# A change to a kernel

A Trainium2 kernel in raw Bass. Each change is traced through the code before it is run; then its result is given, and at the end why.

## The inputs

From the reference program:

~~~python
kernel_name = 'mk_early_fusion_d1_tok_img768_r4_a693d9'
~~~

The reference program's inputs, by name, type and shape:

~~~text
x: float32 [64, 12, 224, 224]
txt: float32 [64, 32, 192]
L0_tok_channel_weights: float32 [12, 192]
L0_attn_norm_scale: float32 [192]
L0_attn_norm_bias: float32 [192]
L0_attn_W_attn: float32 [192, 576]
L0_attn_b_attn: float32 [576]
L0_attn_W_proj: float32 [192, 192]
L0_attn_b_proj: float32 [192]
L0_attn_sinks: float32 [12]
L0_attn_rezero: float32 [1]
L0_ffn_gate_w: float32 [8, 192]
L0_ffn_w13: float32 [8, 1024, 192]
L0_ffn_w2: float32 [8, 192, 512]
L0_ffn_norm_w: float32 [8, 192]
~~~

## The kernel

This version passes the check below. Parts that the changes do not touch are left out, as marked.

~~~python
import math
from contextlib import ExitStack
import numpy as np
import concourse.bass as bass
from concourse import mybir
IMG, PATCH, CH = 224, 16, 12
SIDE = IMG // PATCH
HALF = PATCH // 2
GRP = 4
NG = CH // GRP
XP = GRP * SIDE * 2
XF = HALF * IMG
D = 192
HEADS, HD = 12, 16
PAIRS = HEADS // 2
TXT = 32
T = SIDE * SIDE + TXT
TT = T // 2
IMG1 = SIDE * SIDE - TT
C = D // 2
C1 = C + 1
E, TOPK, HID = 8, 2, 512
NEG = -1e30
FAR = 1 << 20
RW = 204
COL_W, COL_ID = D, D + E
LN_EPS, RMS_EPS = 1e-5, 1e-6
SUB = 4
ROWS = TT * SUB
def capacity(tokens):
    return int(math.ceil(1.25 * TOPK * tokens / E))
# ... lines 32 to 58 left out
    filler = np.zeros((TT, 2, 2, RW), np.uint32)
    for par in range(2):
# ... lines 61 to 77 left out
CONST_NAMES = ["cos", "sin", "ident", "mask_q0", "mask_q1", "mask_k", "sel", "split", "small",
               "before", "patch", "filler"]
class Batch:
    def __init__(self, half, par, lag=0):
        self.par = (par - lag) % 2
        self.half = half + (par - lag) // 2
        self.b = 2 * half + (par - lag)
    def ago(self, n):
        return Batch(self.half, self.par, n)
def wait(eng, sem, value):
    if not (isinstance(value, int) and value <= 0):
        eng.wait_ge(sem, value)
def hold(eng, sem, value, held):
    if not (isinstance(value, int) and value <= 0):
        eng.wait_ge(sem, value)
        eng.sem_inc(held, 1)
def build(nc, x, txt, chan_w, norm_scale, norm_bias, w_attn, b_attn, w_proj, b_proj, sinks,
          rezero, gate_t, w13_t, w2_t, norm_w_t, const, out):
    fp32, fp32r, bf16 = mybir.dt.float32, mybir.dt.float32r, mybir.dt.bfloat16
    u32 = mybir.dt.uint32
    ALU, ACT, AX = mybir.AluOpType, mybir.ActivationFunctionType, mybir.AxisListType
    B = x.shape[0]
    TOKENS = B * T
    CAP = capacity(TOKENS)
    SLOTS = E * CAP
    FILLS = CAP // T
    TILES = CAP // ROWS
    assert FILLS * T == CAP and TILES * ROWS == CAP and TILES % 2 == 0 and B % 2 == 0
    assert CAP % (2 * T) == 0
    moe_rows = nc.dram_tensor("moe_rows", [SLOTS + ROWS, RW], fp32).ap()
    ctx = ExitStack()
    with ctx:
        def sb(name, shape, dt=fp32):
            return ctx.enter_context(nc.sbuf_tensor(name, shape, dt))
        def sem(name):
            return ctx.enter_context(nc.semaphore(name))
        bank = [ctx.enter_context(nc.psum_tensor(f"bank{i}", [128, 512], fp32)) for i in range(8)]
# ... lines 115 to 125 left out
        before = sb("before", [TT, TT], bf16)
        ones = sb("ones", [TT, TT], bf16)
        patch = sb("patch", [XP, SIDE])
        filler = sb("filler", [TT, 2, 2, RW], u32)
# ... lines 130 to 197 left out
        taken = 0
        def view(parts, a, b):
            nonlocal taken
            taken += a * b
            assert taken <= 2 * NG * XF
            return arena[0:parts, taken - a * b:taken].rearrange("p (a b) -> p a b", a=a)
        w_raw = view(128, 2, 2 * HID)
        xr = [view(TT, SUB, RW) for _ in range(2)]
        z = view(TT, SUB, 256)
        act_g = view(128, 2, ROWS)
        hid = view(128, 4, ROWS)
        y = view(TT, SUB, D)
        ys = [view(TT, SUB, D) for _ in range(2)]
        nw = sb("nw", [128, 2])
        w_hi = [sb(f"w_hi{i}", [128, 2, 2 * HID], fp32r) for i in range(2)]
        w_lo = [sb(f"w_lo{i}", [128, 2, 2 * HID], fp32r) for i in range(2)]
        w_dn = [prob[:, 4 * D * i:4 * D * (i + 1)].rearrange("p (j n) -> p j n", j=4) for i in range(2)]
        sq = prob[0:TT, 8 * D:(8 + SUB) * D].rearrange("p (s n) -> p s n", s=SUB)
        ssum = sb("ssum", [TT, SUB])
        rms = sb("rms", [TT, SUB])
        rms2 = sb("rms2", [TT, SUB])
        za_hi = sb("za_hi", [128, ROWS], fp32r)
        za_lo = sb("za_lo", [128, ROWS], fp32r)
        zb_hi = sb("zb_hi", [128, ROWS], fp32r)
        zb = sb("zb", [128, ROWS], fp32r)
        w_slot = sb("w_slot", [TT, SUB])
        who = [sb(f"who{i}", [TT, SUB], u32) for i in range(2)]
        loaded = sem("loaded")
        staged = sem("staged")
        unstaged = sem("unstaged")
        cleared = sem("cleared")
        prepared = sem("prepared")
# ... lines 230 to 232 left out
        held = sem("held")
# ... lines 234 to 239 left out
        spare_set = sem("spare_set")
# ... lines 241 to 276 left out
        w_loaded = sem("w_loaded")
        w_rounded = sem("w_rounded")
        w_split = sem("w_split")
        rows_loaded = [sem(f"rows_loaded{i}") for i in range(2)]
        squared, rms_sum, rms_made, z_scaled, z_made = (sem(n) for n in ("squared", "rms_sum", "rms_made", "z_scaled", "z_made"))
        za_turned, zb_turned = sem("za_turned"), sem("zb_turned")
        za_rounded, zb_rounded = sem("za_rounded"), sem("zb_rounded")
        za_split, zb_split = sem("za_split"), sem("zb_split")
        gate_up = [sem(f"gate_up{j}") for j in range(4)]
        silued = sem("silued")
        hid_made = [sem(f"hid_made{j}") for j in range(4)]
        down = sem("down")
        y_added, y_weighted = sem("y_added"), sem("y_weighted")
        added = [sem(f"added{i}") for i in range(2)]
        N_SMALL = 21
        MASKS = 5
        def setup_sync(sp):
            for dst, src in (
                (cos[:, :, :], const["cos"]), (sin[:, :, :], const["sin"]), (ident[:, :], const["ident"]),
# ... lines 296 to 304 left out
            ):
                with nc.allow_non_contiguous_dma(reason="columns of a few vectors"):
                    sp.dma_start(dst, src).then_inc(loaded, 16)
            for g in range(NG):
                sp.dma_start(chan[:, g, :], chan_w[GRP * g:GRP * (g + 1), :].unsqueeze(1)
                             .to_broadcast([GRP, SIDE * 2, D])).then_inc(loaded, 16)
            sp.wait_ge(cleared, 1)
            sp.dma_start(w_out[0:C, :, :], w_proj.rearrange("(c p) n -> p c n", p=C)).then_inc(loaded, 16)
# ... lines 313 to 316 left out
            for n, (name, parts, width) in enumerate((("mask_q0", TT, 4 * TT), ("mask_q1", TT, 2 * T),
# ... lines 318 to 321 left out
                if len(src.shape) == 3:
                    src = src.rearrange("p a b -> p (a b)")
                sp.dma_start(staging[0:parts, 0:width], src).then_inc(staged, 16)
            sp.wait_ge(loaded, 16 * N_SMALL)
            sp.dma_start(out[TOKENS:TOKENS + ROWS, :].rearrange("(p s) n -> p s n", s=SUB),
                         filler[:, 0, 0, 0:D].bitcast(fp32).unsqueeze(1).to_broadcast([TT, SUB, D])
                         ).then_inc(spare_set, 16)
            sp.dma_start(moe_rows[SLOTS:SLOTS + ROWS, :].rearrange("(a p s) n -> p a (s n)", p=TT, s=2),
                         filler[:, 0:ROWS // T, :, :].bitcast(fp32).rearrange("p a s n -> p a (s n)")
                         ).then_inc(spare_set, 16)
            sp.wait_ge(folded, 1)
            sp.dma_start(w_qkv[C:C1, 1, :], b_fold[:, :]).then_inc(bias_placed, 16)
        x_img = x.rearrange("b (g c) (q r) w -> b (c q) g (r w)", g=NG, r=HALF)
        out_b = out[0:TOKENS, :].rearrange("(b t p) n -> b p t n", t=2, p=TT)
        rows_e = moe_rows[0:SLOTS, :].rearrange("(e f p s) n -> f p e (s n)", e=E, p=TT, s=2)
        def load_image(sp, at):
            wait(sp, x_pooled, NG * (at.b - 1))
            sp.dma_start(xin[at.par][:, :, :], x_img[at.b, :, :, :]).then_inc(x_loaded[at.par], 16)
        def load_text(sp, at):
            wait(sp, ln1_done, at.b - 1)
            wait(sp, h_kept, at.b - 1)
            sp.dma_start(h[at.par][IMG1:TT, 1, :], txt[at.b, :, :]).then_inc(txt_loaded[at.par], 16)
        def fill_slots(sp, at):
            wait(sp, filled[at.par], 16 * at.half)
            sp.dma_start(rows_e[at.b, :, :, :],
                         filler[:, at.par, :, :].bitcast(fp32).rearrange("p s n -> p (s n)")
                         .unsqueeze(1).to_broadcast([TT, E, 2 * RW])).then_inc(filled[at.par], 16)
        def store_h2(sp, at):
            sp.wait_ge(h2_made, at.b + 1)
            sp.dma_start(out_b[at.b, :, :, :], h2[at.par][:, :, :]).then_inc(h2_stored[at.par], 16)
        def setup_vector(dve):
            n = 0
            def done(ins):
                nonlocal n
                n += 1
                ins.then_inc(step0, 1)
            nc.vector.memset(sink_key[:, :], 0.0)
            nc.vector.memset(minus_half[:, :], -0.5)
            nc.vector.memset(w_out[:, :, :], 0.0).then_inc(cleared, 1)
            for tile in (w_qkv[C:C1, :, :], k_t[:, :, :, :].bitcast(fp32), q_t[:, :, :].bitcast(fp32),
                         shift[:, :, :], seen[:, :], val[0][:, :, :, :], val[1][:, :, :, :], row[0][:, :, :],
                         row[1][:, :, :]):
                nc.vector.memset(tile, 0.0)
            done(nc.vector.memset(ones[:, :], 1.0))
            dve.wait_ge(step0, n)
            for tile in (xn[:, :, :, C:C1], yn[:, :, :, C:C1], shift[:, :, 2 * HEADS:2 * HEADS + 2],
                         val[0][:, :, :, HD:HD + 1], val[1][:, :, :, HD:HD + 1]):
                nc.vector.memset(tile, 1.0)
            dve.wait_ge(loaded, 16 * N_SMALL)
            for k, (dst, parts, width) in enumerate((
                    (mask_q0[:, :, :], TT, 4 * TT), (mask_q1[:, :, :], TT, 2 * T), (mask_k[:, :, :], TT, 4 * TT),
                    (sel[:, :, :], 128, HEADS * (TT + 1)), (before[:, :], TT, TT))):
                dve.wait_ge(staged, 16 * (k + 1))
                src = staging[0:parts, 0:width]
                if len(dst.shape) == 3:
                    src = src.rearrange("p (a b) -> p a b", a=dst.shape[1])
                nc.vector.tensor_copy(dst, src).then_inc(unstaged, 1)
            nc.vector.tensor_copy(ident_r[:, :], ident[:, :])
            nc.vector.tensor_scalar(sink_tok[:, :], sink_tok[:, :], 4.0, None, ALU.mult)
            done(nc.vector.tensor_scalar(sink_ones[:, :], sink_key[:, :], 4.0, None, ALU.mult))
            nc.vector.tensor_copy(token[:, :], small[0:TT, 2 * E:2 * E + 2])
            dve.wait_ge(step0, n)
            done(nc.vector.tensor_copy(sink_hi[:, :], sink_ones[:, :]))
            dve.wait_ge(step0, n)
            done(nc.vector.scalar_tensor_tensor(out=sink_ones[:, :], in0=sink_hi[:, :].bitcast(fp32), scalar=split[:, 3:4],
                                                in1=sink_ones[:, :], op0=ALU.mult, op1=ALU.add))
            dve.wait_ge(step0, n)
            dve.wait_ge(unstaged, 4)
            sink_col = staging[:, 0:HEADS]
            dve.wait_ge(unstaged, 5)
            done(nc.vector.tensor_copy(sink_col, sel[:, :, TT:TT + 1].bitcast(fp32).rearrange("p a b -> p (a b)")))
            dve.wait_ge(step0, n)
            sink_at = sel[:, :, TT:TT + 1].rearrange("p a b -> p (a b)")
            done(nc.vector.tensor_tensor(sink_at, sink_ones[:, :], sink_col, ALU.add))
            dve.wait_ge(fold_done, 1)
            nc.vector.tensor_tensor(b_fold[:, 0:288], bank[0][0:1, 0:288], b_row[:, 0:288], ALU.add)
            nc.vector.tensor_tensor(b_fold[:, 288:576], bank[1][0:1, 0:288], b_row[:, 288:576],
                                    ALU.add).then_inc(folded, 1)
            for c in range(2):
                nc.vector.tensor_scalar(w_qkv[0:C, c, :], w_qkv[0:C, c, :], scale_col[:, c:c + 1], None, ALU.mult)
            nc.vector.tensor_scalar(w_out[:, :, :], w_out[:, :, :], rez[:, 0:1], None,
                                    ALU.mult).then_inc(prepared, 1)
            dve.wait_ge(prepared, 1)
            dve.wait_ge(step0, n)
        def setup_tensor(pe):
            pe.wait_ge(loaded, 16 * N_SMALL)
            for half in range(2):
                for c in range(2):
                    last = nc.tensor.matmul(bank[half][0:1, 0:288], bias_col[:, c:c + 1],
                                            w_qkv[0:C, c, 288 * half:288 * (half + 1)],
                                            start=(c == 0), stop=(c == 1))
            last.then_inc(fold_done, 1)
            pe.wait_ge(prepared, 1)
            pe.wait_ge(bias_placed, 16)
        TURNS = (0, 3, 1, 4, 2, 5)
        def pool_image(dve, at, g):
            if g == 0:
                dve.wait_ge(x_loaded[at.par], 16 * (at.half + 1))
                wait(dve, x_spread, at.b - 1)
            ins = nc.vector.tensor_reduce(
                pooled[at.par][:, g, :], xin[at.par][:, g, :].rearrange("p (r j c) -> p j r c", r=HALF, c=PATCH),
                AX.XY, ALU.add)
            ins.then_inc(x_pooled, 1)
        def norm1_stats(dve, at):
# ... lines 426 to 436 left out
            nc.vector.tensor_scalar(var1[:, :], mv1[:, :, 1:2].rearrange("p a b -> p (a b)"), LN_EPS, None,
                                    ALU.add).then_inc(ln1_step, 1)
        def norm1_apply(dve, at):
            n = at.b + 1
            dve.wait_ge(ln1_step, 4 * n)
            wait(dve, xn_turned, n - 1)
            for t in range(2):
                ins = nc.vector.tensor_scalar(xn[:, t, :, 0:C], h[at.par][:, t, :].rearrange("p (c k) -> p c k", c=2),
                                              mv1[:, t, 0:1], rstd1[:, t:t + 1], ALU.subtract, ALU.mult)
            ins.then_inc(ln1_done, 1)
        def rotate(dve, at, t):
            n = at.b + 1
            dve.wait_ge(qk_made[t], n)
            wait(dve, qk_rotated[t], 2 * at.b)
            src = bank[6 + t][0:TT, 0:2 * D]
            nc.vector.tensor_tensor(rot_c[:, t, :].rearrange("p (a k) -> p a k", k=8), src.rearrange("p (a k) -> p a k", k=8),
                                    cos[:, t, :].unsqueeze(1).to_broadcast([TT, 48, 8]), ALU.mult)
            nc.vector.tensor_tensor(rot_s[:, t, :].rearrange("p (a k) -> p a k", k=16), src.rearrange("p (a k) -> p a k", k=16),
                                    sin[:, t, :].unsqueeze(1).to_broadcast([TT, 24, 16]), ALU.mult).then_inc(qk_read[t], 1)
        def split_qk(dve, at, r):
            dve.wait_ge(qk_rounded, 6 * at.b + r + 1)
# ... lines 458 to 475 left out
        def max_scores(dve, at, k):
# ... lines 477 to 482 left out
            else:
                kk = k - 3
                dst, src = top[:, 1, 2 * kk:2 * kk + 2], bank[(k + 2) % 4][0:TT, 0:2 * T].rearrange("p (a n) -> p a n", a=2)
            nc.vector.tensor_reduce(dst, src, AX.X, ALU.max).then_inc(maxed[k], 1)
        def make_shift(dve, at):
            n = at.b + 1
# ... lines 489 to 496 left out
        def split_shift(dve, at):
            dve.wait_ge(shift_rounded, at.b + 1)
            nc.vector.scalar_tensor_tensor(out=shift_t[:, :], in0=shift_hi[:, :].bitcast(fp32), scalar=split[:, 2:3],
                                           in1=bank[5][:, 0:T], op0=ALU.mult, op1=ALU.add).then_inc(shift_ready, 1)
        def normalize(dve, at, t):
            n = at.b + 1
            dve.wait_ge(y_turned[t], n)
            src = bank[4 + t][0:TT, 0:3 * 128].rearrange("p (a k) -> p a k", k=32)
            nc.vector.reciprocal(rden[:, t, :], src[:, :, HD:HD + 1].rearrange("p a b -> p (a b)")).then_inc(den_ready, 1)
            dve.wait_ge(den_ready, 2 * at.b + t + 1)
            if t == 0:
# ... lines 508 to 512 left out
        def residual(dve, at):
            n = at.b + 1
            dve.wait_ge(projected, n)
            dve.wait_ge(h_kept, n)
            wait(dve, h2_stored[at.par], 16 * at.half)
            nc.vector.tensor_tensor(h2[at.par][:, :, :], bank[5][0:TT, 0:2 * D].rearrange("p (t n) -> p t n", t=2),
                                    h_keep[:, :, :], ALU.add).then_inc(h2_made, 1)
        def norm2_stats(dve, at):
            n = at.b + 1
# ... lines 522 to 530 left out
            nc.vector.tensor_scalar(var2[:, :], mv2[:, :, 1:2].rearrange("p a b -> p (a b)"), LN_EPS, None,
                                    ALU.add).then_inc(ln2_step, 1)
        def norm2_apply(dve, at):
            n = at.b + 1
            dve.wait_ge(ln2_step, 4 * n)
            wait(dve, scattered[at.par], 64 * at.half)
            for t in range(2):
                ins = nc.vector.tensor_scalar(row[at.par][:, t, 0:D], h2[at.par][:, t, :], mv2[:, t, 0:1], rstd2[:, t:t + 1],
                                              ALU.subtract, ALU.mult)
            ins.then_inc(ln2_done, 1)
        def choose(dve, at):
# ... lines 542 to 560 left out
            wait(dve, seen_counted, at.b)
            nc.vector.tensor_tensor(hot_sum[:, :, :], hot[:, :, 0, :], hot[:, :, 1, :], ALU.add).then_inc(hots_summed, 1)
        def weigh(dve, at):
            n = at.b + 1
# ... lines 565 to 602 left out
        def spread_patches(pool, at):
            wait(pool, h_summed, at.b)
            for g in range(NG):
                pool.wait_ge(x_pooled, NG * at.b + g + 1)
                ins = nc.gpsimd.tensor_tensor(spread[:, g, :].rearrange("p (i j) -> p i j", j=SIDE),
                                              pooled[at.par][:, g, :].unsqueeze(1).to_broadcast([XP, SIDE, SIDE]),
                                              patch[:, :].unsqueeze(2).to_broadcast([XP, SIDE, SIDE]), ALU.mult)
            ins.then_inc(x_spread, 1)
        def inverse_std(pool, at, var, rstd, ln_step):
            pool.wait_ge(ln_step, 4 * at.b + 3)
            nc.gpsimd.tensor_tensor(rstd[:, :], var[:, :], minus_half[:, 0:2], ALU.pow).then_inc(ln_step, 1)
# ... lines 614 to 624 left out
        def copy_h(act, at):
            n = at.b + 1
            act.wait_ge(h_summed, n)
            wait(act, ln1_done, at.b - 1)
            wait(act, h_kept, at.b - 1)
            nc.scalar.activation(h[at.par][:, 0, :], bank[6][0:TT, 0:D], ACT.Copy)
            nc.scalar.activation(h[at.par][0:IMG1, 1, :], bank[6][0:IMG1, D:2 * D], ACT.Copy).then_inc(h_copied, 1)
        def keep_h(act, at):
            act.wait_ge(h_copied, at.b + 1)
            act.wait_ge(txt_loaded[at.par], 16 * (at.half + 1))
            wait(act, h2_made, at.b)
            nc.scalar.activation(h_keep[:, :, :], h[at.par][:, :, :], ACT.Copy).then_inc(h_kept, 1)
        def copy_xn(act, at):
            act.wait_ge(xn_turned, at.b + 1)
            wait(act, v_made, at.b)
            nc.scalar.activation(xn_t[:, :, :], bank[7][0:C1, 0:2 * T].rearrange("p (c n) -> p c n", c=2),
                                 ACT.Copy).then_inc(xn_ready, 1)
        def copy_v(act, at):
            act.wait_ge(v_made, at.b + 1)
            wait(act, attended[2], at.b - 1)
            nc.scalar.activation(val[at.par][0:TT, :, :, 0:HD].rearrange("p t a k -> p (t a) k"),
                                 bank[6][0:TT, 0:2 * D].rearrange("p (a k) -> p a k", k=HD), ACT.Copy).then_inc(v_ready, 1)
        def round_qk(act, at, r):
            n = at.b + 1
            act.wait_ge(qk_turned[r], n)
            if r >= 2:
                act.wait_ge(qk_split[r - 2], n)
            else:
                wait(act, qk_split[r + 4], at.b)
            nc.scalar.activation(rounded[r % 2][:, :], bank[r % 4][:, 0:4 * TT], ACT.Copy).then_inc(qk_rounded, 1)
        def round_shift(act, at):
            act.wait_ge(shift_turned, at.b + 1)
            wait(act, shift_ready, at.b)
            nc.scalar.activation(shift_hi[:, :], bank[5][:, 0:T], ACT.Copy).then_inc(shift_rounded, 1)
# ... lines 659 to 671 left out
        def copy_y(act, at):
            act.wait_ge(attended[2], at.b + 1)
            wait(act, y_turned[1], at.b)
            nc.scalar.activation(y_t[:, 0:2, :], bank[4][:, 0:2 * T].rearrange("p (a n) -> p a n", a=2), ACT.Copy)
            nc.scalar.activation(y_t[:, 2, :], bank[5][:, 0:T], ACT.Copy).then_inc(y_copied, 1)
        def copy_yn(act, at):
            act.wait_ge(yn_turned, at.b + 1)
            wait(act, projected, at.b)
            nc.scalar.activation(yn_t[:, :, :], bank[4][0:C1, 0:2 * T].rearrange("p (c n) -> p c n", c=2),
                                 ACT.Copy).then_inc(yn_ready, 1)
        def copy_xf(act, at):
            act.wait_ge(xf_turned, at.b + 1)
            wait(act, gated, at.b)
            nc.scalar.activation(xf_t[:, :, :], bank[4][0:C, 0:2 * T].rearrange("p (c n) -> p c n", c=2),
                                 ACT.Copy).then_inc(xf_ready, 1)
        def exp_gap(act, at):
            act.wait_ge(gaps_made, at.b + 1)
            wait(act, weights_made, at.b)
            nc.scalar.activation(gexp[:, :], gap[:, :], ACT.Exp).then_inc(gate_exp, 1)
# ... lines 691 to 700 left out
        def turn_xn(pe, at):
            n = at.b + 1
            pe.wait_ge(ln1_done, n)
            wait(pe, qk_read[1], at.b)
            for c in range(2):
                for t in range(2):
                    ins = nc.tensor.transpose(bank[7][0:C1, T * c + TT * t:T * c + TT * (t + 1)], xn[:, t, c, :], ident[0:TT, 0:TT])
            ins.then_inc(xn_turned, 1)
        def make_qk(pe, at, t):
            n = at.b + 1
            pe.wait_ge(xn_ready, n)
            for c in range(2):
                ins = nc.tensor.matmul(bank[6 + t][0:TT, 0:2 * D], xn_t[:, c, TT * t:TT * (t + 1)], w_qkv[:, c, 0:2 * D],
                                       start=(c == 0), stop=(c == 1))
            ins.then_inc(qk_made[t], 1)
        def make_v(pe, at):
            n = at.b + 1
            pe.wait_ge(qk_read[0], n)
            for t in range(2):
                for c in range(2):
                    ins = nc.tensor.matmul(bank[6][0:TT, D * t:D * (t + 1)], xn_t[:, c, TT * t:TT * (t + 1)],
                                           w_qkv[:, c, 2 * D:3 * D], start=(c == 0), stop=(c == 1))
            ins.then_inc(v_made, 1)
# ... lines 724 to 762 left out
        def turn_shift(pe, at):
            n = at.b + 1
            pe.wait_ge(shift_made, n)
            wait(pe, h2_made, at.b)
            for t in range(2):
                ins = nc.tensor.transpose(bank[5][:, TT * t:TT * (t + 1)], shift[:, t, :], ident[0:TT, 0:TT])
            ins.then_inc(shift_turned, 1)
# ... lines 770 to 810 left out
        def after(at, n=1):
            return min(at.b + 1 + n, B) if isinstance(at.b, int) else at.b + 1 + n
        def turn_y(pe, at, t):
            n = at.b + 1
            if t == 0:
                pe.wait_ge(y_copied, n)
            for g in range(3):
                ins = nc.tensor.transpose(bank[4 + t][0:TT, 128 * g:128 * (g + 1)], y_t[:, g, TT * t:TT * (t + 1)], ident[:, :])
            ins.then_inc(y_turned[t], 1)
        def turn_yn(pe, at):
            n = at.b + 1
            pe.wait_ge(y_normed, 2 * n)
            for c in range(2):
                for t in range(2):
                    ins = nc.tensor.transpose(bank[4][0:C1, T * c + TT * t:T * c + TT * (t + 1)], yn[:, t, c, :], ident[0:TT, 0:TT])
            ins.then_inc(yn_turned, 1)
        def project(pe, at):
            n = at.b + 1
            pe.wait_ge(yn_ready, n)
            for t in range(2):
                for c in range(2):
                    ins = nc.tensor.matmul(bank[5][0:TT, D * t:D * (t + 1)], yn_t[:, c, TT * t:TT * (t + 1)], w_out[:, c, :],
                                           start=(c == 0), stop=(c == 1))
            ins.then_inc(projected, 1)
        def turn_xf(pe, at):
            n = at.b + 1
            pe.wait_ge(ln2_done, n)
            for c in range(2):
                for t in range(2):
                    ins = nc.tensor.transpose(bank[4][0:C, T * c + TT * t:T * c + TT * (t + 1)], row[at.par][:, t, C * c:C * (c + 1)],
                                              ident[0:TT, 0:TT])
            ins.then_inc(xf_turned, 1)
        def gate_logits(pe, at):
            n = at.b + 1
            pe.wait_ge(xf_ready, n)
            pe.wait_ge(shift_ready, after(at))
            for t in range(2):
                for c in range(2):
                    ins = nc.tensor.matmul(bank[5][0:TT, E * t:E * (t + 1)], xf_t[:, c, TT * t:TT * (t + 1)], gate[:, c, :],
                                           start=(c == 0), stop=(c == 1))
            ins.then_inc(gated, 1)
# ... lines 852 to 1004 left out
        PEEL = 6
        def steps(eng, step):
            def one(half, par, known):
                i = 2 * half + par if known else None
                step(eng, *(Batch(half, par, lag) if not known or 0 <= i - lag < B else None for lag in range(4)))
            for i in range(PEEL):
                one(i // 2, i % 2, True)
            with eng.Fori(PEEL // 2, B // 2) as half:
                one(half, 0, False)
                one(half, 1, False)
            for i in range(B, B + 3):
                one(i // 2, i % 2, True)
        def pass1_sync(sp):
            def one(half, par, fill, known=None):
                p, a, z = (Batch(half, par, lag) if known is None or 0 <= known - lag < B else None for lag in (0, 1, 3))
                if p:
                    load_image(sp, p)
                if a:
                    load_text(sp, a)
                if fill:
                    fill_slots(sp, p)
                if z:
                    store_h2(sp, z)
            for i in range(PEEL):
                one(i // 2, i % 2, i < FILLS, i)
            with sp.Fori(PEEL // 2, FILLS // 2) as half:
                one(half, 0, True)
                one(half, 1, True)
            with sp.Fori(FILLS // 2, B // 2) as half:
                one(half, 0, False)
                one(half, 1, False)
            for i in range(B, B + 3):
                one(i // 2, i % 2, False, i)
# ... lines 1038 to 1061 left out
        def scatter_waits(pool, z, fill):
            if fill or (fill is None and z.b < FILLS):
                pool.wait_ge(filled[z.par], 16 * (z.half + 1))
            else:
                pool.wait_ge(filled[z.par], 16 * (FILLS // 2))
            scatter_rows(pool, z)
        def scatter_rows(pool, at):
            pool.wait_ge(row_whole, at.b + 1)
            hold(pool, routed, at.b + 1, held)
            for t in range(2):
                for k in range(TOPK):
                    nc.gpsimd.indirect_dma_start(
                        out=moe_rows[0:SLOTS, :],
                        out_offset=bass.IndirectOffsetOnAxis(ap=slot[at.par][:, 2 * t + k:2 * t + k + 1], axis=0),
                        in_=row[at.par][:, t, :], in_offset=None, bounds_check=SLOTS - 1, oob_is_err=False,
                    ).then_inc(scattered[at.par], 16)
        rows_n = moe_rows.rearrange("(n p s) w -> n p s w", p=TT, s=SUB)
        def load_expert(sp, e):
            sp.wait_ge(w_split, e) if not isinstance(e, int) or e else None
            if not isinstance(e, int) or e:
                sp.wait_ge(down, TILES * (e - 1)) if not isinstance(e, int) or e > 1 else None
            for dst, src in ((w_raw[:, 0, :], w13_t[e, 0:128, :]), (w_raw[0:64, 1, :], w13_t[e, 128:D, :]),
                             (w_raw[64:128, 1, :], w13_t[e, 128:D, :]),
                             (nw[:, 0:1], norm_w_t[e, 0:128, :]), (nw[0:64, 1:2], norm_w_t[e, 128:D, :]),
                             (nw[64:128, 1:2], norm_w_t[e, 128:D, :])):
                sp.dma_start(dst, src).then_inc(w_loaded, 16)
        def load_down(sp, e, par):
            sp.dma_start(w_dn[par][:, :, :], w2_t[e, :, :].rearrange("(j p) n -> p j n", p=128)).then_inc(w_loaded, 16)
        def load_rows(sp, n, par, pair):
            wait(sp, y_weighted, n - 1)
            wait(sp, z_made, n - 1)
            sp.dma_start(xr[par][:, :, :], rows_n[n, :, :, :]).then_inc(rows_loaded[par], 16)
        def round_expert(act, e, par):
            act.wait_ge(w_loaded, 112 * (e + 1))
            wait(act, down, TILES * (e - 1))
            for c in range(2):
                ins = nc.scalar.activation(w_hi[par][:, c, :], w_raw[:, c, :], ACT.Copy, scale=nw[:, c:c + 1])
            ins.then_inc(w_rounded, 1)
        def split_expert(dve, e, par):
            dve.wait_ge(w_rounded, e + 1)
            for c in range(2):
                ins = nc.vector.scalar_tensor_tensor(out=w_lo[par][:, c, :], in0=w_raw[:, c, :], scalar=nw[:, c:c + 1],
                                                     in1=w_hi[par][:, c, :].bitcast(fp32), op0=ALU.mult, op1=ALU.subtract)
            ins.then_inc(w_split, 1)
        def square_rows(act, n, par, pair):
            act.wait_ge(rows_loaded[par], 16 * (pair + 1))
            wait(act, rms_sum, n)
            for s in range(SUB):
                ins = nc.scalar.activation(sq[:, s, :], xr[par][:, s, 0:D], ACT.Square, accum_out=ssum[:, s:s + 1])
            ins.then_inc(squared, 1)
        def make_z(dve, n, par):
            dve.wait_ge(squared, n + 1)
            nc.vector.tensor_scalar(rms[:, :], ssum[:, :], 1.0 / D, RMS_EPS / 4.0, ALU.mult, ALU.add).then_inc(rms_sum, 1)
            dve.wait_ge(rms_made, n + 1)
            wait(dve, zb_turned, n)
            for s in range(SUB):
                ins = nc.vector.tensor_scalar(z[:, s, 0:D], xr[par][:, s, 0:D], rms2[:, s:s + 1], None, ALU.mult)
            ins.then_inc(z_scaled, 1)
            dve.wait_ge(z_scaled, n + 1)
            nc.vector.tensor_copy(z[:, :, D:256], z[:, :, 128:D]).then_inc(z_made, 1)
        def turn_z(pe, n):
            pe.wait_ge(z_made, n + 1)
            wait(pe, za_split, n)
            wait(pe, zb_split, n)
            for s in range(SUB):
                ins = nc.tensor.transpose(bank[4][:, TT * s:TT * (s + 1)], z[:, s, 0:128], ident[0:TT, 0:TT])
            ins.then_inc(za_turned, 1)
            for s in range(SUB):
                ins = nc.tensor.transpose(bank[5][:, TT * s:TT * (s + 1)], z[:, s, 128:256], ident[0:TT, 0:TT])
            ins.then_inc(zb_turned, 1)
        def round_z(act, n):
            act.wait_ge(za_turned, n + 1)
            nc.scalar.activation(za_hi[:, :], bank[4][:, 0:ROWS], ACT.Copy).then_inc(za_rounded, 1)
            act.wait_ge(zb_turned, n + 1)
            nc.scalar.activation(zb_hi[:, :], bank[5][:, 0:ROWS], ACT.Copy).then_inc(zb_rounded, 1)
        def split_z(dve, n):
            dve.wait_ge(za_rounded, n + 1)
            nc.vector.tensor_tensor(za_lo[:, :], bank[4][:, 0:ROWS], za_hi[:, :].bitcast(fp32), ALU.subtract).then_inc(za_split, 1)
            dve.wait_ge(zb_rounded, n + 1)
            nc.vector.tensor_copy(zb[0:64, :], zb_hi[0:64, :].bitcast(fp32))
            nc.vector.tensor_tensor(zb[64:128, :], bank[5][64:128, 0:ROWS], zb_hi[64:128, :].bitcast(fp32),
                                    ALU.subtract).then_inc(zb_split, 1)
        def expert_up(pe, n, e_par, j):
            if j == 0:
                pe.wait_ge(za_split, n + 1)
# ... lines 1147 to 1160 left out
            ins.then_inc(gate_up[j], 1)
        def silu(act, n, j):
            act.wait_ge(gate_up[j], n + 1)
            if j >= 2:
                act.wait_ge(hid_made[j - 2], n + 1)
            else:
                wait(act, hid_made[j + 2], n)
            nc.scalar.activation(act_g[:, j % 2, :], bank[2 * (j % 2)][:, 0:ROWS], ACT.Silu).then_inc(silued, 1)
        def make_hid(dve, n, j):
            dve.wait_ge(silued, 4 * n + j + 1)
            if j == 0:
                wait(dve, down, n)
            nc.vector.tensor_tensor(hid[:, j, :], bank[2 * (j % 2) + 1][:, 0:ROWS], act_g[:, j % 2, :], ALU.mult).then_inc(hid_made[j], 1)
        def expert_down(pe, n, e_par):
            wait(pe, y_added, n)
            for j in range(4):
                pe.wait_ge(hid_made[j], n + 1)
                for s in range(SUB):
                    ins = nc.tensor.matmul(bank[6 + s // 2][0:TT, D * (s % 2):D * (s % 2 + 1)], hid[:, j, TT * s:TT * (s + 1)],
                                           w_dn[e_par][:, j, :], start=(j == 0 and s % 2 == 0), stop=(j == 3),
                                           skip_group_check=True)
            ins.then_inc(down, 1)
        def weigh_rows(dve, n, par, pair, e):
            dve.wait_ge(down, n + 1)
            wait(dve, added[par], 16 * SUB * pair)
            for s in range(0, SUB, 2):
                ins = nc.vector.tensor_tensor(y[:, s:s + 2, :], bank[6 + s // 2][0:TT, 0:2 * D].rearrange("p (s n) -> p s n", s=2),
                                              xr[par][:, s:s + 2, 0:D], ALU.add)
            nc.vector.tensor_copy(w_slot[:, :].unsqueeze(2), xr[par][:, :, bass.ds(COL_W + e, 1)])
            nc.vector.tensor_copy(who[par][:, :].unsqueeze(2), xr[par][:, :, COL_ID:COL_ID + 1].bitcast(u32)).then_inc(y_added, 1)
            dve.wait_ge(y_added, n + 1)
            for s in range(SUB):
                ins = nc.vector.tensor_scalar(ys[par][:, s, :], y[:, s, :], w_slot[:, s:s + 1], None, ALU.mult)
            ins.then_inc(y_weighted, 1)
        def inverse_rms(pool, n):
            pool.wait_ge(rms_sum, n + 1)
            nc.gpsimd.tensor_tensor(rms2[:, :], rms[:, :], minus_half[:, 0:SUB], ALU.pow).then_inc(rms_made, 1)
        def add_rows(pool, n, par, pair):
            pool.wait_ge(y_weighted, n + 1)
            if par:
                hold(pool, added[0], 16 * SUB * (pair + 1), held)
            else:
                hold(pool, added[1], 16 * SUB * pair, held)
            for s in range(SUB):
                nc.gpsimd.indirect_dma_start(
                    out=out[:, :], out_offset=bass.IndirectOffsetOnAxis(ap=who[par][:, s:s + 1], axis=0),
                    in_=ys[par][:, s, :], in_offset=None, bounds_check=TOKENS + ROWS - 1, oob_is_err=True,
                    compute_op=ALU.add).then_inc(added[par], 16)
        PT = TILES // 2
        def over_tiles(eng, tile, between=None):
            def expert(e, e_par):
                def pair_of(k):
                    pair = e * PT + k
                    for par in range(2):
                        tile(2 * pair + par, e, e_par, par, pair)
                pair_of(0)
                if between:
                    between(e + 1, 1 - e_par)
                with eng.Fori(1, PT) as k:
                    pair_of(k)
            expert(0, 0)
            expert(1, 1)
            with eng.Fori(1, E // 2) as e2:
                expert(2 * e2, 0)
                expert(2 * e2 + 1, 1)
        def ahead(n, par, pair):
            return n + 1, 1 - par, pair + par
        block = ctx.enter_context(nc.Block())
        @block.sync
        def _(sp):
            setup_sync(sp)
            pass1_sync(sp)
            sp.wait_ge(x_pooled, NG * B)
            sp.wait_ge(attended[2], B)
            load_expert(sp, 0)
            load_down(sp, 0, 0)
            for par in range(2):
                sp.wait_ge(scattered[par], 64 * (B // 2))
            load_rows(sp, 0, 0, 0)
            def tile(n, e, e_par, par, pair):
                n1, par1, pair1 = ahead(n, par, pair)
                sp.wait_ge(z_made, n)
                sp.wait_ge(y_weighted, n)
                sp.dma_start(xr[par1][:, :, :], rows_n[n1, :, :, :]).then_inc(rows_loaded[par1], 16)
            def between(e, par):
                hold(sp, w_split, e, held)
                hold(sp, down, TILES * (e - 1), held)
                for dst, src in ((w_raw[:, 0, :], w13_t[e, 0:128, :]), (w_raw[0:64, 1, :], w13_t[e, 128:D, :]),
                                 (w_raw[64:128, 1, :], w13_t[e, 128:D, :]),
                                 (nw[:, 0:1], norm_w_t[e, 0:128, :]), (nw[0:64, 1:2], norm_w_t[e, 128:D, :]),
                                 (nw[64:128, 1:2], norm_w_t[e, 128:D, :]),
                                 (w_dn[par][:, :, :], w2_t[e, :, :].rearrange("(j p) n -> p j n", p=128))):
                    sp.dma_start(dst, src).then_inc(w_loaded, 16)
            over_tiles(sp, tile, between)
        @block.gpsimd
        def _(pool):
            pool.wait_ge(prepared, 1)
            pass1_gpsimd(pool)
            for par in range(2):
                pool.wait_ge(h2_stored[par], 16 * (B // 2))
            pool.wait_ge(spare_set, 32)
            inverse_rms(pool, 0)
            def tile(n, e, e_par, par, pair):
                inverse_rms(pool, n + 1)
                add_rows(pool, n, par, pair)
            over_tiles(pool, tile)
            for par in range(2):
                pool.wait_ge(added[par], 16 * SUB * E * PT)
        @block.vector
        def _(dve):
            setup_vector(dve)
            steps(dve, step_vector)
            split_expert(dve, 0, 0)
            make_z(dve, 0, 0)
            split_z(dve, 0)
            def tile(n, e, e_par, par, pair):
                n1, par1, pair1 = ahead(n, par, pair)
                make_hid(dve, n, 0)
                make_hid(dve, n, 1)
                make_z(dve, n1, par1)
                make_hid(dve, n, 2)
                make_hid(dve, n, 3)
                split_z(dve, n1)
                weigh_rows(dve, n, par, pair, e)
            over_tiles(dve, tile, lambda e, par: split_expert(dve, e, par))
        @block.scalar
        def _(act):
            act.wait_ge(prepared, 1)
            steps(act, step_scalar)
            round_expert(act, 0, 0)
            square_rows(act, 0, 0, 0)
            round_z(act, 0)
            def tile(n, e, e_par, par, pair):
                n1, par1, pair1 = ahead(n, par, pair)
                silu(act, n, 0)
                silu(act, n, 1)
                square_rows(act, n1, par1, pair1)
                silu(act, n, 2)
                silu(act, n, 3)
                round_z(act, n1)
            over_tiles(act, tile, lambda e, par: round_expert(act, e, par))
        @block.tensor
        def _(pe):
            setup_tensor(pe)
            steps(pe, step_tensor)
            pe.wait_ge(w_split, 1)
            turn_z(pe, 0)
            def tile(n, e, e_par, par, pair):
                if par == 0:
                    pe.wait_ge(w_split, e + 1)
                for j in range(4):
                    expert_up(pe, n, e_par, j)
                turn_z(pe, n + 1)
                expert_down(pe, n, e_par)
            over_tiles(pe, tile)
def kernel(**inputs):
    import concourse.bacc as bacc
    from concourse.bass_utils import run_bass_kernel_spmd
    def host(name):
        return np.asarray(inputs[name])
# ... lines 1321 to 1339 left out
    for name, a in list(arrays.items()) + [("const_" + k, v) for k, v in fixed.items()]:
        a = np.ascontiguousarray(a)
        feeds[f"in_{name}"] = a
        aps[name] = nc.dram_tensor(f"in_{name}", a.shape, mybir.dt.from_np(a.dtype), kind="ExternalInput").ap()
    out = nc.dram_tensor("out", [tokens + ROWS, D], mybir.dt.float32, kind="ExternalOutput").ap()
# ... lines 1345 to 1348 left out
~~~

## The check

Each version is built for the chip and then run in the instruction-level simulator with its race detector on. The run must end, and the outputs must be finite and agree with the reference within bounds. A version can fail by a data race, a semaphore race, a deadlock, NaN or inf, wrong values, a read of memory that it has not written, or a refusal by the build. The simulator fills memory that was never written with NaN and refuses most reads of bytes that still belong to an earlier tile. The race detector takes semaphore waits and drains, with what follows from them, as order. Queue order serves between TensorE's matmuls and transposes, except in the row-tile case below; on another engine it does not order a compute instruction's write after an earlier compute instruction's read, whatever the distance. It also counts as data races, when nothing orders them, two engines on one PSUM bank and 32-partition quadrant, reads included; two matmuls from different row tiles of one tiling mode into one bank and quadrant; and two Pool instructions in which different Q7 cores both read or both write the same 16 partitions, the cores being counted from each operand's start partition. A wait on an engine's compute instruction covers its earlier compute instructions. Most reads of SBUF or PSUM bytes last written under another tensor's name are refused, padding included.

## Change 1, to the kernel above

~~~diff
--- before.py
+++ after.py
@@ -104,7 +104,7 @@
     TILES = CAP // ROWS
     assert FILLS * T == CAP and TILES * ROWS == CAP and TILES % 2 == 0 and B % 2 == 0
     assert CAP % (2 * T) == 0
-    moe_rows = nc.dram_tensor("moe_rows", [SLOTS + ROWS, RW], fp32).ap()
+    moe_rows = nc.dram_tensor("moe_rows", [SLOTS + 2 * ROWS, RW], fp32).ap()
     ctx = ExitStack()
     with ctx:
         def sb(name, shape, dt=fp32):
@@ -206,7 +206,7 @@
         z = view(TT, SUB, 256)
         act_g = view(128, 2, ROWS)
         hid = view(128, 4, ROWS)
-        y = view(TT, SUB, D)
+        xw = view(TT, SUB, D)
         ys = [view(TT, SUB, D) for _ in range(2)]
         nw = sb("nw", [128, 2])
         w_hi = [sb(f"w_hi{i}", [128, 2, 2 * HID], fp32r) for i in range(2)]
@@ -220,7 +220,7 @@
         za_lo = sb("za_lo", [128, ROWS], fp32r)
         zb_hi = sb("zb_hi", [128, ROWS], fp32r)
         zb = sb("zb", [128, ROWS], fp32r)
-        w_slot = sb("w_slot", [TT, SUB])
+        w_slot = [sb(f"w_slot{i}", [TT, SUB]) for i in range(2)]
         who = [sb(f"who{i}", [TT, SUB], u32) for i in range(2)]
         loaded = sem("loaded")
         staged = sem("staged")
@@ -286,7 +286,7 @@
         silued = sem("silued")
         hid_made = [sem(f"hid_made{j}") for j in range(4)]
         down = sem("down")
-        y_added, y_weighted = sem("y_added"), sem("y_weighted")
+        numbered, x_weighted, y_weighted = sem("numbered"), sem("x_weighted"), sem("y_weighted")
         added = [sem(f"added{i}") for i in range(2)]
         N_SMALL = 21
         MASKS = 5
@@ -326,9 +326,9 @@
             sp.dma_start(out[TOKENS:TOKENS + ROWS, :].rearrange("(p s) n -> p s n", s=SUB),
                          filler[:, 0, 0, 0:D].bitcast(fp32).unsqueeze(1).to_broadcast([TT, SUB, D])
                          ).then_inc(spare_set, 16)
-            sp.dma_start(moe_rows[SLOTS:SLOTS + ROWS, :].rearrange("(a p s) n -> p a (s n)", p=TT, s=2),
-                         filler[:, 0:ROWS // T, :, :].bitcast(fp32).rearrange("p a s n -> p a (s n)")
-                         ).then_inc(spare_set, 16)
+            sp.dma_start(moe_rows[SLOTS:SLOTS + 2 * ROWS, :].rearrange("(a p s) n -> p a (s n)", p=TT, s=2),
+                         filler[:, 0, :, :].bitcast(fp32).rearrange("p s n -> p (s n)").unsqueeze(1)
+                         .to_broadcast([TT, 2 * ROWS // T, 2 * RW])).then_inc(spare_set, 16)
             sp.wait_ge(folded, 1)
             sp.dma_start(w_qkv[C:C1, 1, :], b_fold[:, :]).then_inc(bias_placed, 16)
         x_img = x.rearrange("b (g c) (q r) w -> b (c q) g (r w)", g=NG, r=HALF)
@@ -1076,20 +1076,14 @@
                         in_=row[at.par][:, t, :], in_offset=None, bounds_check=SLOTS - 1, oob_is_err=False,
                     ).then_inc(scattered[at.par], 16)
         rows_n = moe_rows.rearrange("(n p s) w -> n p s w", p=TT, s=SUB)
-        def load_expert(sp, e):
-            sp.wait_ge(w_split, e) if not isinstance(e, int) or e else None
-            if not isinstance(e, int) or e:
-                sp.wait_ge(down, TILES * (e - 1)) if not isinstance(e, int) or e > 1 else None
+        def load_expert(sp, e, par):
             for dst, src in ((w_raw[:, 0, :], w13_t[e, 0:128, :]), (w_raw[0:64, 1, :], w13_t[e, 128:D, :]),
                              (w_raw[64:128, 1, :], w13_t[e, 128:D, :]),
                              (nw[:, 0:1], norm_w_t[e, 0:128, :]), (nw[0:64, 1:2], norm_w_t[e, 128:D, :]),
-                             (nw[64:128, 1:2], norm_w_t[e, 128:D, :])):
+                             (nw[64:128, 1:2], norm_w_t[e, 128:D, :]),
+                             (w_dn[par][:, :, :], w2_t[e, :, :].rearrange("(j p) n -> p j n", p=128))):
                 sp.dma_start(dst, src).then_inc(w_loaded, 16)
-        def load_down(sp, e, par):
-            sp.dma_start(w_dn[par][:, :, :], w2_t[e, :, :].rearrange("(j p) n -> p j n", p=128)).then_inc(w_loaded, 16)
-        def load_rows(sp, n, par, pair):
-            wait(sp, y_weighted, n - 1)
-            wait(sp, z_made, n - 1)
+        def load_rows(sp, n, par):
             sp.dma_start(xr[par][:, :, :], rows_n[n, :, :, :]).then_inc(rows_loaded[par], 16)
         def round_expert(act, e, par):
             act.wait_ge(w_loaded, 112 * (e + 1))
@@ -1110,8 +1104,6 @@
                 ins = nc.scalar.activation(sq[:, s, :], xr[par][:, s, 0:D], ACT.Square, accum_out=ssum[:, s:s + 1])
             ins.then_inc(squared, 1)
         def make_z(dve, n, par):
-            dve.wait_ge(squared, n + 1)
-            nc.vector.tensor_scalar(rms[:, :], ssum[:, :], 1.0 / D, RMS_EPS / 4.0, ALU.mult, ALU.add).then_inc(rms_sum, 1)
             dve.wait_ge(rms_made, n + 1)
             wait(dve, zb_turned, n)
             for s in range(SUB):
@@ -1119,6 +1111,21 @@
             ins.then_inc(z_scaled, 1)
             dve.wait_ge(z_scaled, n + 1)
             nc.vector.tensor_copy(z[:, :, D:256], z[:, :, 128:D]).then_inc(z_made, 1)
+        def mean_square(dve, n, par, e):
+            dve.wait_ge(squared, n + 1)
+            nc.vector.tensor_copy(w_slot[par][:, :].unsqueeze(2), xr[par][:, :, bass.ds(COL_W + e, 1)])
+            nc.vector.tensor_scalar(rms[:, :], ssum[:, :], 1.0 / D, RMS_EPS / 4.0, ALU.mult, ALU.add).then_inc(rms_sum, 1)
+        def take_numbers(dve, n, par, pair):
+            dve.wait_ge(rows_loaded[par], 16 * (pair + 1))
+            wait(dve, added[par], 16 * SUB * pair)
+            nc.vector.tensor_copy(who[par][:, :].unsqueeze(2),
+                                  xr[par][:, :, COL_ID:COL_ID + 1].bitcast(u32)).then_inc(numbered, 1)
+        def weigh_x(act, n, par):
+            act.wait_ge(rms_sum, n + 1)
+            wait(act, y_weighted, n)
+            for s in range(SUB):
+                ins = nc.scalar.activation(xw[:, s, :], xr[par][:, s, 0:D], ACT.Copy, scale=w_slot[par][:, s:s + 1])
+            ins.then_inc(x_weighted, 1)
         def turn_z(pe, n):
             pe.wait_ge(z_made, n + 1)
             wait(pe, za_split, n)
@@ -1172,7 +1179,7 @@
                 wait(dve, down, n)
             nc.vector.tensor_tensor(hid[:, j, :], bank[2 * (j % 2) + 1][:, 0:ROWS], act_g[:, j % 2, :], ALU.mult).then_inc(hid_made[j], 1)
         def expert_down(pe, n, e_par):
-            wait(pe, y_added, n)
+            wait(pe, y_weighted, n)
             for j in range(4):
                 pe.wait_ge(hid_made[j], n + 1)
                 for s in range(SUB):
@@ -1180,23 +1187,20 @@
                                            w_dn[e_par][:, j, :], start=(j == 0 and s % 2 == 0), stop=(j == 3),
                                            skip_group_check=True)
             ins.then_inc(down, 1)
-        def weigh_rows(dve, n, par, pair, e):
+        def weigh_rows(dve, n, par):
             dve.wait_ge(down, n + 1)
-            wait(dve, added[par], 16 * SUB * pair)
-            for s in range(0, SUB, 2):
-                ins = nc.vector.tensor_tensor(y[:, s:s + 2, :], bank[6 + s // 2][0:TT, 0:2 * D].rearrange("p (s n) -> p s n", s=2),
-                                              xr[par][:, s:s + 2, 0:D], ALU.add)
-            nc.vector.tensor_copy(w_slot[:, :].unsqueeze(2), xr[par][:, :, bass.ds(COL_W + e, 1)])
-            nc.vector.tensor_copy(who[par][:, :].unsqueeze(2), xr[par][:, :, COL_ID:COL_ID + 1].bitcast(u32)).then_inc(y_added, 1)
-            dve.wait_ge(y_added, n + 1)
+            dve.wait_ge(x_weighted, n + 1)
             for s in range(SUB):
-                ins = nc.vector.tensor_scalar(ys[par][:, s, :], y[:, s, :], w_slot[:, s:s + 1], None, ALU.mult)
+                ins = nc.vector.scalar_tensor_tensor(
+                    out=ys[par][:, s, :], in0=bank[6 + s // 2][0:TT, D * (s % 2):D * (s % 2 + 1)], scalar=w_slot[par][:, s:s + 1],
+                    in1=xw[:, s, :], op0=ALU.mult, op1=ALU.add)
             ins.then_inc(y_weighted, 1)
         def inverse_rms(pool, n):
             pool.wait_ge(rms_sum, n + 1)
             nc.gpsimd.tensor_tensor(rms2[:, :], rms[:, :], minus_half[:, 0:SUB], ALU.pow).then_inc(rms_made, 1)
         def add_rows(pool, n, par, pair):
             pool.wait_ge(y_weighted, n + 1)
+            pool.wait_ge(numbered, n + 1)
             if par:
                 hold(pool, added[0], 16 * SUB * (pair + 1), held)
             else:
@@ -1212,12 +1216,14 @@
                 def pair_of(k):
                     pair = e * PT + k
                     for par in range(2):
-                        tile(2 * pair + par, e, e_par, par, pair)
+                        next_e = e + 1 if par and isinstance(k, int) and k == PT - 1 else e
+                        tile(2 * pair + par, e, e_par, par, pair, next_e)
                 pair_of(0)
                 if between:
                     between(e + 1, 1 - e_par)
-                with eng.Fori(1, PT) as k:
+                with eng.Fori(1, PT - 1) as k:
                     pair_of(k)
+                pair_of(PT - 1)
             expert(0, 0)
             expert(1, 1)
             with eng.Fori(1, E // 2) as e2:
@@ -1232,25 +1238,20 @@
             pass1_sync(sp)
             sp.wait_ge(x_pooled, NG * B)
             sp.wait_ge(attended[2], B)
-            load_expert(sp, 0)
-            load_down(sp, 0, 0)
+            load_expert(sp, 0, 0)
             for par in range(2):
                 sp.wait_ge(scattered[par], 64 * (B // 2))
-            load_rows(sp, 0, 0, 0)
-            def tile(n, e, e_par, par, pair):
-                n1, par1, pair1 = ahead(n, par, pair)
-                sp.wait_ge(z_made, n)
-                sp.wait_ge(y_weighted, n)
-                sp.dma_start(xr[par1][:, :, :], rows_n[n1, :, :, :]).then_inc(rows_loaded[par1], 16)
+            for par in range(2):
+                load_rows(sp, par, par)
+            def tile(n, e, e_par, par, pair, next_e):
+                sp.wait_ge(z_made, n + 1)
+                sp.wait_ge(x_weighted, n + 1)
+                sp.wait_ge(numbered, n + 1)
+                load_rows(sp, n + 2, par)
             def between(e, par):
                 hold(sp, w_split, e, held)
                 hold(sp, down, TILES * (e - 1), held)
-                for dst, src in ((w_raw[:, 0, :], w13_t[e, 0:128, :]), (w_raw[0:64, 1, :], w13_t[e, 128:D, :]),
-                                 (w_raw[64:128, 1, :], w13_t[e, 128:D, :]),
-                                 (nw[:, 0:1], norm_w_t[e, 0:128, :]), (nw[0:64, 1:2], norm_w_t[e, 128:D, :]),
-                                 (nw[64:128, 1:2], norm_w_t[e, 128:D, :]),
-                                 (w_dn[par][:, :, :], w2_t[e, :, :].rearrange("(j p) n -> p j n", p=128))):
-                    sp.dma_start(dst, src).then_inc(w_loaded, 16)
+                load_expert(sp, e, par)
             over_tiles(sp, tile, between)
         @block.gpsimd
         def _(pool):
@@ -1260,7 +1261,7 @@
                 pool.wait_ge(h2_stored[par], 16 * (B // 2))
             pool.wait_ge(spare_set, 32)
             inverse_rms(pool, 0)
-            def tile(n, e, e_par, par, pair):
+            def tile(n, e, e_par, par, pair, next_e):
                 inverse_rms(pool, n + 1)
                 add_rows(pool, n, par, pair)
             over_tiles(pool, tile)
@@ -1270,18 +1271,21 @@
         def _(dve):
             setup_vector(dve)
             steps(dve, step_vector)
+            mean_square(dve, 0, 0, 0)
+            make_z(dve, 0, 0)
             split_expert(dve, 0, 0)
-            make_z(dve, 0, 0)
             split_z(dve, 0)
-            def tile(n, e, e_par, par, pair):
+            take_numbers(dve, 0, 0, 0)
+            def tile(n, e, e_par, par, pair, next_e):
                 n1, par1, pair1 = ahead(n, par, pair)
+                mean_square(dve, n1, par1, next_e)
                 make_hid(dve, n, 0)
-                make_hid(dve, n, 1)
                 make_z(dve, n1, par1)
-                make_hid(dve, n, 2)
-                make_hid(dve, n, 3)
+                for j in range(1, 4):
+                    make_hid(dve, n, j)
                 split_z(dve, n1)
-                weigh_rows(dve, n, par, pair, e)
+                take_numbers(dve, n1, par1, pair1)
+                weigh_rows(dve, n, par)
             over_tiles(dve, tile, lambda e, par: split_expert(dve, e, par))
         @block.scalar
         def _(act):
@@ -1289,15 +1293,15 @@
             steps(act, step_scalar)
             round_expert(act, 0, 0)
             square_rows(act, 0, 0, 0)
+            weigh_x(act, 0, 0)
             round_z(act, 0)
-            def tile(n, e, e_par, par, pair):
+            def tile(n, e, e_par, par, pair, next_e):
                 n1, par1, pair1 = ahead(n, par, pair)
-                silu(act, n, 0)
-                silu(act, n, 1)
                 square_rows(act, n1, par1, pair1)
-                silu(act, n, 2)
-                silu(act, n, 3)
+                for j in range(4):
+                    silu(act, n, j)
                 round_z(act, n1)
+                weigh_x(act, n1, par1)
             over_tiles(act, tile, lambda e, par: round_expert(act, e, par))
         @block.tensor
         def _(pe):
@@ -1305,7 +1309,7 @@
             steps(pe, step_tensor)
             pe.wait_ge(w_split, 1)
             turn_z(pe, 0)
-            def tile(n, e, e_par, par, pair):
+            def tile(n, e, e_par, par, pair, next_e):
                 if par == 0:
                     pe.wait_ge(w_split, e + 1)
                 for j in range(4):
~~~

### Trace

1. Hunks in order.
- `moe_rows` grows to `SLOTS + 2 * ROWS` rows.
- `y` becomes `xw`, same shape, in the arena.
- `w_slot` becomes two tiles.
- `y_added` goes; `numbered` and `x_weighted` come.
- The spare fill covers 2*ROWS rows from `filler[:, 0]`.
- `load_expert` absorbs `load_down`; `load_rows` loses its waits.
- `make_z` loses its mean step; `mean_square`, `take_numbers` and `weigh_x` are new.
- `expert_down` waits on `y_weighted`.
- `weigh_rows` becomes one `scalar_tensor_tensor` per s.
- `add_rows` waits on `numbered`.
- `over_tiles` peels the last pair and passes `next_e`.
- SP prefetches n+2; the DVE, ACT, Pool and PE bodies follow.

2. Sizes. T = 228, TT = 114, ROWS = 456. The asserts make 0.3125·B a multiple of 4, so B = 64 is the smallest fit: CAP = 4560, FILLS = 20, TILES = 10, PT = 5, 80 tiles. The last SP trip, n = 79, reads `rows_n[81]`; 82 tiles exist. The fill has a = 912/228 = 4, matching `2 * ROWS // T` = 4, with 2·RW = 408 on both sides. In bounds.

3. Is the spare area written before tiles 80 and 81 are read? The fill and the loads both leave SP, and the Trainium skill's DMA page says that a shared queue does not order them. Pool does `pool.wait_ge(spare_set, 32)` before `inverse_rms(pool, 0)`; `rms_made` leads to `z_made`, which SP awaits in every tile. Ordered. Rows 0 and 1 load after both `scattered` waits, whose scatters waited on `filled`. The arena bytes of xr[1] are free after `x_pooled` reaches NG*B, a wait that precedes both loads.

4. Does load n+2 overwrite xr[par] while tile n still reads it? Readers are `square_rows` and `weigh_x` (ACT), and `mean_square`, `make_z` and `take_numbers` (DVE). SP waits `z_made` n+1, which covers `mean_square(n)` and `make_z(n)` before it; `x_weighted` n+1, which covers `square_rows(n)`; and `numbered` n+1. `weigh_rows` no longer touches xr. All five readers are behind a wait.

5. w_slot[par], first trip: `mean_square(0)` writes w_slot[0] ahead of the instruction that raises `rms_sum` to 1; `weigh_x(0)` waits for 1. `weigh_rows(0)` waits `x_weighted` 1, so it follows the write. The next write is `mean_square(2)`, in DVE tile 1. Is it ordered after the reads by `weigh_rows(0)` on the same engine? Queue order would not serve. `weigh_x(1)` at the end of ACT tile 0 waits `y_weighted` 1, `square_rows(2)` follows it on ACT, and `mean_square(2)` waits `squared` 3. That chain orders both the DVE and the ACT readers, and repeats with n.

6. xw is single. `weigh_x(n+1)` waits `y_weighted` n+1, set by the last read in `weigh_rows(n)`; `weigh_rows(n+1)` waits `x_weighted` n+2. Its first write, by ACT, follows `rms_sum` 1, which DVE raises only after pass 1, so the former arena users are done.

7. rms, rms2 and ssum after the split of `make_z`. `mean_square(n+1)` rewrites rms, read by Pool's `inverse_rms(n)`; `make_z(n)` earlier on DVE waited `rms_made` n+1. `inverse_rms(n+1)` rewrites rms2 after `rms_sum` n+2, raised after `make_z(n)` on DVE. `square_rows(n+1)` rewrites ssum after `rms_sum` n+1. Each reuse has a wait.

8. The removed wait `wait(dve, added[par], 16 * SUB * pair)` guarded ys and who. It now stands in `take_numbers(n)`, which DVE runs before `weigh_rows(n)`. For n = 2: pair 1, value 64, all four adds of tile 0. So ys[0] and who[0] are free. Pool needs who and ys: `numbered` and `y_weighted` n+1 are both awaited before the DMAs.

9. PSUM banks 6 and 7: `expert_down(n)` waits `y_weighted` n, now the last bank reader, where `y_added` stood. `weigh_rows` waits `down` n+1. Its operands are one PSUM tensor, one SBUF tensor and an SBUF scalar, all from partition 0; the Trainium skill's PSUM page allows one PSUM tensor input on VectorE. The ACT scale is a [P,1] pointer. Legal.

10. Deadlock, first tiles. ACT: `round_expert`, `square_rows(0)`, then `weigh_x(0)` needs `rms_sum` 1. DVE runs `mean_square(0)` first, needing only `squared` 1. `make_z(0)` gets `rms_made` from Pool; `split_expert` needs `w_rounded`, already given; PE then turns z, ACT rounds, DVE splits.
Tile n: `mean_square(n+1)` needs `square_rows(n+1)`, first in ACT's tile; its rows were issued by SP in tile n-1 (n = 0: the preload), on counts from tile n-2. `make_z(n+1)` needs Pool's `inverse_rms(n+1)`, behind `add_rows(n-1)`, which needs `weigh_rows(n-1)`, already past. `split_z(n+1)` needs `round_z(n+1)`, which ACT runs before `weigh_x(n+1)`; only the latter waits on `weigh_rows(n)`. `take_numbers(n+1)` needs the adds of n-1. No cycle. The body of `expert_up` is partly left out; its printed wait is on `za_split`.

11. Could `rows_loaded` or `added` be met by mixed increments? Load n+2 is issued after `numbered` n+1 and `x_weighted` n+1, hence after both waits for tile n; only one load per parity is outstanding. `added[par]` cannot grow for tile n before `numbered` n+1. `numbered`, `x_weighted` and `y_weighted` each have one incrementing engine.

12. `next_e`. In the loop k is not an int, so e stays; a middle trip k = 2, par 1, leads to pair 3 of the same expert. At k = 4, par 1, n+1 opens expert e+1, and `e + 1` is taken; par 0 keeps e. After e = 7 it is 8: column 192+8 = 200, the id column, within RW = 204. The w_slot read there belongs to tile 80, which is never added to `out`. Its bits are a row number used under a bounds check, hence a small denormal, not NaN. The filler's construction is left out, but its rows were already squared as spare input.

13. Values: (down + x)·w became down·w + x·w with the same w and x; only rounding moves. `load_expert(sp, e, par)` issues seven DMAs, still 112 per expert, after both holds. The final load of tile 81 has no consumer, so no read races with it.

14. Weighing. No fault follows from the printed lines. The riskiest access is the rewrite of w_slot[par] two tiles later on the DVE that still reads it; `wait(act, y_weighted, n)` in `weigh_x`, followed by `squared`, closes it. Remaining risk lies in the unseen part of `expert_up` and in the builder. The forecast is that the version would pass.

Verdict before the run: it passes the check (chance of passing: 87 in 100).

### Result

The version failed with a semaphore race.

~~~text
SemaphoreRace: The program ends on core 0 but no engine of the core is ordered after these semaphore increments. Wait for each on core 0 before the program ends (a plain Pool drain also waits for Pool's own DMAs):
  semaphore $225 rows_loaded1: SP (I-641) (incremented it to 656)
~~~

## Trying a fix

The message says that the program can end with no engine ordered after the SP instruction I-641, the load that raises `rows_loaded1` to 656. Change 1 made SP run two tiles ahead with `load_rows(sp, n + 2, par)`. With 80 tiles, as step 2 derives, n = 79 loads tile 81, the 41st load of parity 1: 16 * 41 = 656. The last `square_rows` and `take_numbers` are for tile 80, which covers parity 0 up to 656; parity 1 is awaited only to 640, for tile 79. So nothing waits for tile 81. A repair that keeps this load has to supply a wait for 16 * (E * PT + 1) on `rows_loaded[1]`. SP can take it after `over_tiles`, which keeps the uniform prefetch; dropping the load would need the last SP tile singled out. The other printed DMA counters that change 1 touches keep waits.

~~~diff
--- before.py
+++ after.py
@@ -1254,4 +1254,5 @@
                 load_expert(sp, e, par)
             over_tiles(sp, tile, between)
+            sp.wait_ge(rows_loaded[1], 16 * (E * PT + 1))
         @block.gpsimd
         def _(pool):
~~~

E * PT = 40, so the new wait asks for 656, exactly the count of parity 1 after tile 81. SP takes it after issuing its last load, so it cannot block. It adds no tile, increment or memory. The remaining risk is a fault shown only after this end check, such as a value out of bounds; steps 4 to 8 and 13 give little reason to expect one. Chance of passing: 92 in 100.

The patched version passed the check.

The run confirms that a wait for 656 on `rows_loaded[1]` closes the end check and that no second fault stood behind it; the patched version was not run on a chip. The patch cures the fault: SP really waits for tile 81's load. It keeps the whole two-tile prefetch and gives up only SP's freedom to end before that load lands. Pool's final waits, beside those on `added`, would be another place.

## Why change 1 failed

The deciding rule is stated by the message: some engine of the core must be ordered after such an increment before the program ends. It asks nothing about who reads the loaded bytes.

Before the change, SP loaded only n+1, so its last load, tile 80, was met by the wait in `square_rows`, which ACT runs one tile ahead.

Harm on a chip is unclear: no printed line of the failing version reads tile 81's data, though the Trainium skill's DMA page requires a DMA semaphore to be 0 at first use (not run).

The trace in hindsight. Step 13 stopped short: "The final load of tile 81 has no consumer, so no read races with it." The sentence is true. It had the decisive fact and tested it only as a data race on the bytes. It did not ask who waits for that load's `.then_inc(rows_loaded[par], 16)`.

Step 11 considered only mixed increments on `rows_loaded` and did not compare the last increment with the last wait. The printed code gives both, from SP's `n + 2` and from `ahead`. SP's block in the failing version ends with `over_tiles(sp, tile, between)` and no wait, and Pool's final waits are on `added` only.

Step 14's "No fault follows from the printed lines" is false for the same reason. Steps 2 and 12 hold: tile 81 is in bounds, and tile 80 is the last one that ACT and DVE look ahead to. The patched version passed with the data ordering of steps 4 to 8 left as it was.

To carry over. When a change deepens a DMA prefetch, compare for each semaphore that a DMA increments the last value posted with the last value some engine waits for; some engine of the core must be ordered after a surplus load's increment before the program ends, for example by a wait, even if nothing reads its data (for Pool's own DMAs a plain Pool drain also serves, as the message says).
